# Moving the first batch's Wv transpose and value projection into the prologue, with placeholder uses in the step schedule and scores issued before transposes

A Trainium2 kernel in raw Bass, reviewed for correctness before it was run.

## The reference

~~~python
import numpy as np
import jax
import jax.numpy as jnp
def _softmax(x, axis=-1):
    return jax.nn.softmax(x, axis=axis)
def _gelu(x):
    return jax.nn.gelu(x, approximate=True)
def _silu(x):
    return jax.nn.silu(x)
def _sigmoid(x):
    return jax.nn.sigmoid(x)
def _layernorm(x, axis=-1, eps=1e-05):
    m = jnp.mean(x, axis=axis, keepdims=True)
    v = jnp.var(x, axis=axis, keepdims=True)
    return (x - m) / jnp.sqrt(v + eps)
def _scatter_add(tgt, idx, src, axis=0):
    return tgt.at[idx].add(src)
def _segment_sum(src, seg, n):
    return jax.ops.segment_sum(src, seg, n)
kernel_name = 'mk_flamingo_gated_d1_seqx_r4_e9f7d0'
def setup_inputs(seed: int=0):
    np.random.seed(seed)
    _w = jnp.asarray
    def _rec_inputs():
        import jax
        import jax.numpy as jnp
        _rk = jax.random.key(seed)
        x = -0.0002928 + 1 * jax.random.normal(jax.random.fold_in(_rk, 1), (4, 512, 256), jnp.float32)
        _lenS = 512 - jax.random.randint(jax.random.fold_in(_rk, 7), (4,), 0, max(1, 512 // 4) + 1, jnp.int32)
        _lenS2 = 512 - jax.random.randint(jax.random.fold_in(_rk, 8), (4,), 0, max(1, 512 // 4) + 1, jnp.int32)
        _ctx_1024P = jax.random.normal(jax.random.fold_in(_rk, 11), (4, 16, 256), jnp.float32)
        _ctx_1024c = jax.random.dirichlet(jax.random.fold_in(_rk, 511), 0.3 * jnp.ones((16,), jnp.float32), (4, 512))
        _ctx_1024t = jnp.einsum('bsk,bkd->bsd', _ctx_1024c, _ctx_1024P)
        _ctx_1024t = _ctx_1024t * jax.lax.rsqrt(jnp.mean(jnp.square(_ctx_1024t)) + 1e-12) * 0.953939
        ctx_1024 = -1.39393e-06 + 0.999914 * (_ctx_1024t + 0.3 * jax.random.normal(jax.random.fold_in(_rk, 611), (4, 512, 256), jnp.float32))
        _validS = jnp.arange(512)[None, :] < _lenS[:, None]
        _validS2 = jnp.arange(512)[None, :] < _lenS2[:, None]
        _causal = jnp.tril(jnp.ones((512, 512), dtype=bool))
        mask_Bx1xSxS2_ik1 = jnp.where(jnp.broadcast_to(_validS2[:, None, None, :], (4, 1, 512, 512)), 1, 0).astype(jnp.int32)
        _g = jax.random.normal(jax.random.fold_in(_rk, 9001), (2, 1), jnp.float32)
        _g = jnp.sign(_g) * jnp.maximum(jnp.abs(_g), 1.0) + (_g == 0) * 1.0
        g_xattn = _g[0]
        g_ffn = _g[1]
        return (x, ctx_1024, mask_Bx1xSxS2_ik1, g_xattn, g_ffn)
    x, ctx_1024, mask_Bx1xSxS2_ik1, g_xattn, g_ffn = _rec_inputs()
    def _L0_xattn_setup():
        import jax, jax.numpy as jnp
        import numpy as np
        B, S, E, H = (2, 512, 256, 16)
        D = E // H
        key = jax.random.key(seed)
        ks = jax.random.split(key, 14)
        inp = {'query': jax.random.normal(ks[0], (B, S, E), jnp.float32), 'key': jax.random.normal(ks[1], (B, S, E), jnp.float32), 'value': jax.random.normal(ks[2], (B, S, E), jnp.float32), 'adj': jax.random.normal(ks[3], (S, S), jnp.float32), 'mask': jax.random.randint(ks[4], (B, 1, S, S), 0, 2, jnp.int32)}
        sc = 1.0 / np.sqrt(E)
        inp['Wq'] = jax.random.normal(ks[5], (E, E), jnp.float32) * sc
        inp['bq'] = jax.random.normal(ks[6], (E,), jnp.float32) * sc
        inp['Wk'] = jax.random.normal(ks[7], (E, E), jnp.float32) * sc
        inp['bk'] = jax.random.normal(ks[8], (E,), jnp.float32) * sc
        inp['Wv'] = jax.random.normal(ks[9], (E, E), jnp.float32) * sc
        inp['bv'] = jax.random.normal(ks[10], (E,), jnp.float32) * sc
        inp['Wo'] = jax.random.normal(ks[11], (E, E), jnp.float32) * sc
        inp['bo'] = jax.random.normal(ks[12], (E,), jnp.float32) * sc
        return inp
    _L0_xattn_all = _L0_xattn_setup()
    _L0_xattn_in = {k: v for k, v in _L0_xattn_all.items() if k in ('adj', 'Wq', 'bq', 'Wk', 'bk', 'Wv', 'bv', 'Wo', 'bo')}
    del _L0_xattn_all
    def _L0_ffn_setup():
        import jax, jax.numpy as jnp
        import numpy as np
        B, S, H, E, DFF = (4, 1024, 256, 8, 1024)
        key = jax.random.key(seed)
        k0, k1, k2, k3 = jax.random.split(key, 4)
        hidden_states = jax.random.normal(k0, (B, S, H), dtype=jnp.float32)
        gate_w = jax.random.normal(k1, (E, H), dtype=jnp.float32) * 0.02
        w1 = jax.random.normal(k2, (E, H, DFF), dtype=jnp.float32) * 0.02
        b1 = jnp.zeros((E, DFF), dtype=jnp.float32)
        w2 = jax.random.normal(k3, (E, DFF, H), dtype=jnp.float32) * 0.02
        b2 = jnp.zeros((E, H), dtype=jnp.float32)
        return {'hidden_states': hidden_states, 'gate_w': gate_w, 'w1': w1, 'b1': b1, 'w2': w2, 'b2': b2}
    _L0_ffn_all = _L0_ffn_setup()
    _L0_ffn_in = {k: v for k, v in _L0_ffn_all.items() if k in ('gate_w', 'w1', 'b1', 'w2', 'b2')}
    del _L0_ffn_all
    return {'x': x, 'ctx_1024': ctx_1024, 'mask_Bx1xSxS2_ik1': mask_Bx1xSxS2_ik1, 'g_xattn': g_xattn, 'g_ffn': g_ffn, 'L0_xattn_adj': _L0_xattn_in['adj'], 'L0_xattn_Wq': _L0_xattn_in['Wq'], 'L0_xattn_bq': _L0_xattn_in['bq'], 'L0_xattn_Wk': _L0_xattn_in['Wk'], 'L0_xattn_bk': _L0_xattn_in['bk'], 'L0_xattn_Wv': _L0_xattn_in['Wv'], 'L0_xattn_bv': _L0_xattn_in['bv'], 'L0_xattn_Wo': _L0_xattn_in['Wo'], 'L0_xattn_bo': _L0_xattn_in['bo'], 'L0_ffn_gate_w': _L0_ffn_in['gate_w'], 'L0_ffn_w1': _L0_ffn_in['w1'], 'L0_ffn_b1': _L0_ffn_in['b1'], 'L0_ffn_w2': _L0_ffn_in['w2'], 'L0_ffn_b2': _L0_ffn_in['b2']}
def reference(x, ctx_1024, mask_Bx1xSxS2_ik1, g_xattn, g_ffn, L0_xattn_adj, L0_xattn_Wq, L0_xattn_bq, L0_xattn_Wk, L0_xattn_bk, L0_xattn_Wv, L0_xattn_bv, L0_xattn_Wo, L0_xattn_bo, L0_ffn_gate_w, L0_ffn_w1, L0_ffn_b1, L0_ffn_w2, L0_ffn_b2):
    import jax
    import jax.numpy as jnp
    def _L0_xattn_ref(query, key, value, adj, mask, Wq, bq, Wk, bk, Wv, bv, Wo, bo):
        import jax, jax.numpy as jnp
        import numpy as np
        B, S, E, H = (2, 512, 256, 16)
        D = E // H
        b, s, _ = query.shape
        def heads(x, W, bias):
            y = jnp.einsum('bse,ef->bsf', x, W.T) + bias
            return y.reshape(b, s, H, D).transpose(0, 2, 1, 3)
        Q = heads(query, Wq, bq)
        K = heads(key, Wk, bk)
        V = heads(value, Wv, bv)
        scores = jnp.einsum('bhqd,bhkd->bhqk', Q, K) / jnp.sqrt(jnp.float32(D))
        scores = scores + adj[None, None, :, :]
        scores = jnp.where(mask == 0, jnp.float32(-jnp.inf), scores)
        weights = jax.nn.softmax(scores, axis=-1)
        out = jnp.einsum('bhqk,bhkd->bhqd', weights, V)
        out = out.transpose(0, 2, 1, 3).reshape(b, s, E)
        return jnp.einsum('bse,ef->bsf', out, Wo.T) + bo
    def _L0_ffn_ref(hidden_states, gate_w, w1, b1, w2, b2):
        import jax, jax.numpy as jnp
        import numpy as np
        B, S, H, E, DFF = (4, 1024, 256, 8, 1024)
        b, s, h = hidden_states.shape
        x = hidden_states.reshape(-1, h)
        gate_logits = x @ gate_w.T
        gate_probs = jax.nn.softmax(gate_logits, axis=-1)
        expert_idx = jnp.argmax(gate_probs, axis=-1)
        expert_w = jnp.take_along_axis(gate_probs, expert_idx[:, None], axis=1)[:, 0]
        out = jnp.zeros_like(x)
        n_experts = w1.shape[0]
        for e in range(n_experts):
            ye = jax.nn.relu(x @ w1[e] + b1[e]) @ w2[e] + b2[e]
            sel = (expert_idx == e)[:, None]
            out = out + jnp.where(sel, ye * expert_w[:, None], 0.0)
        return out.reshape(b, s, h)
    x = x + jnp.tanh(g_xattn[0]) * _L0_xattn_ref(_layernorm(x, axis=-1), ctx_1024, ctx_1024, L0_xattn_adj, mask_Bx1xSxS2_ik1, L0_xattn_Wq, L0_xattn_bq, L0_xattn_Wk, L0_xattn_bk, L0_xattn_Wv, L0_xattn_bv, L0_xattn_Wo, L0_xattn_bo)
    x = x + jnp.tanh(g_ffn[0]) * _L0_ffn_ref(_layernorm(x, axis=-1), L0_ffn_gate_w, L0_ffn_w1, L0_ffn_b1, L0_ffn_w2, L0_ffn_b2)
    return x
_drawn_inputs = setup_inputs
def setup_inputs(seed=0):
    import zlib
    import numpy as np
    out = dict(_drawn_inputs(seed))
    spreads = {'L0_ffn_b1': (0.0, 0.8), 'L0_ffn_b2': (0.0, 0.445)}
    factors = {'L0_xattn_bq': 5.13, 'L0_xattn_bk': 8.0}
    for name, (base, spread) in spreads.items():
        noise = np.random.default_rng([zlib.crc32(name.encode()), seed]).standard_normal(out[name].shape)
        drawn = base * np.exp(spread * noise) if base else spread * noise
        out[name] = jnp.asarray(drawn.astype(out[name].dtype))
    for name, factor in factors.items():
        out[name] = (out[name] * factor).astype(out[name].dtype)
    return out
~~~

## The kernel before

This version passed the check below.

Parts that the change does not touch are left out, as marked.

~~~python
from contextlib import ExitStack
import concourse.bass as bass
from concourse import mybir
ALU = mybir.AluOpType
ACT = mybir.ActivationFunctionType
AX = mybir.AxisListType
F32 = mybir.dt.float32
BF16 = mybir.dt.bfloat16
I32 = mybir.dt.int32
ds = bass.ds
P = 128
EPS = 1e-5
SHUT = 1e28
BIG = 3e38
K_PARTS = (3, 3, 2)
PAIRS = sum(K_PARTS)
def build(nc, x, ctx_in, mask, g_xattn, g_ffn, adj, Wq, bq, Wk, bk, Wv, bv, Wo, bo,
          gate_w, w1, b1, w2, b2, out):
    B, S, E = x.shape
    X, _, DFF = w1.shape
    D = P // PAIRS
    H = E // D
    QT = S // P
    EC = E // P
    FC = DFF // P
    TOK = B * S
    NT = TOK // P
    SLOTS = NT + X - 1
    SLOTS_R = SLOTS + SLOTS % 2
    KNOWN = TOK - TOK // B
    EARLY = -(-(KNOWN - X * (P - 1)) // P)
    LATE = SLOTS - EARLY
    LATE_R = SLOTS_R - EARLY
    EROWS = 5
    EOUT = 4
    assert LATE % 2 == 0
    HG = 4
    ENTRY = 8
    NG = H // HG
    QH = 2
    GROUPS = QH * NG
    QPG = QT // QH
    TPG = QPG * HG
    TILES = GROUPS * TPG
    HALF = S // QH
    VW = 32
    HALF_ORDER = (0, 2, 1, 3)
    NQ = P // (HG * D)
    assert (D, H, E, S, NQ) == (16, 16, 256, 512, 2)
    NB = 6
    NS = 3
    NTB = 2
    LT = 4
    LE = 4
    LP = LE + 1
    LO = LP + QT
    LAG = LO + 1
    FIRST_ACT = (5, 3, 0, 0)
    ACT_SHIFTS = (3, 6)
    LAST_ACT_SHIFTS = (60, 63)
    def shift_on_act(n, last):
        return n % 8 in ACT_SHIFTS or last and n in LAST_ACT_SHIFTS
    def act_shifts(n, last=False):
        return sum(1 for i in range(n) if shift_on_act(i, last))
    def pool_shifts(n, last=False):
        return n - act_shifts(n, last)
    def before(n, bufs):
        t = n % TILES
        if t >= bufs:
            return n - bufs
        if n < TILES:
            return None
        return n - t - 1 - (TILES - 1 - t) % bufs
    PRO = ["Wq", "Wk", "small", "next x", "next x", "next ctx", "next ctx", "next q", "next k", "next q", "next k",
           "Wv", "bv", "Wo", "bias", "gate"]
    PRE = len(PRO)
    FIRST_NEXT = PRO.index("next x")
    NEXT = 8
    TAIL_A = [(16, "heads", 0), (18, "heads", 1), (23, "turn", 0), (25, "turn", 1), (29, "out", 0),
              (33, "out", 1), (38, "normed", 0), (41, "normed", 1), (44, "gate", (0, 1)), (51, "rank", 0)]
    USES = sorted([(10, "values", 0), (11, "values", 1)] + TAIL_A
                  + [(12, "next x", 0), (14, "next x", 1), (17, "next ctx", 0), (22, "next ctx", 1),
                     (19, "next q", 0), (26, "next k", 0), (30, "next q", 1), (35, "next k", 1)]
                  + [(43, "heads", 2), (46, "heads", 3), (49, "turn", 2), (52, "turn", 3), (53, "out", 2),
                     (55, "out", 3), (61, "normed", 2), (66, "gate", (2,)), (65, "normed", 3),
                     (68, "gate", (3,))], key=lambda use: use[0])
    LAST_USES = sorted([(10, "values", 0), (11, "values", 1), (13, "heads", 0), (14, "heads", 1), (16, "turn", 0),
                        (18, "turn", 1), (20, "out", 0), (22, "out", 1), (27, "normed", 0), (29, "normed", 1),
                        (31, "gate", (0, 1)), (39, "rank", 0), (45, "heads", 2), (46, "heads", 3), (48, "turn", 2),
                        (50, "turn", 3), (52, "out", 2), (55, "out", 3), (60, "normed", 2), (62, "gate", (2,)),
                        (65, "normed", 3), (67, "gate", (3,))], key=lambda use: use[0])
    LAST_TAIL = [("heads", 0), ("heads", 1), ("rank", 0), ("turn", 0), ("turn", 1), ("out", 0), ("out", 1),
                 ("normed", 0), ("normed", 1), ("gate", (0, 1)), ("rank", 1)]
    RANKED = ((0, 2), (2, 4))
    FIRST_RANK = (68, 70, 71, 72)
    NEXT_USES = [(k, w, a) for k, w, a in USES if w.startswith("next")]
    ACT_AT, VE_AT, ACT_QK_AT, VE_QK_AT = 1, 1, 2, 3
    OUT_STATS_AT = VE_AT + 1
    OUT_RSTD = ({32: 0, 38: 1, 54: 2, 59: 3}, {23: 0, 25: 1, 55: 2, 59: 3})
    ROW_STEPS = ({36: 0, 39: 1, 58: 2, 63: 3}, {25: 0, 27: 1, 57: 2, 61: 3})
    SHIFT_STEP, EXP_STEP, PICK_STEPS = (45, 33), (46, 34), ((47, 48, 52), (35, 36, 37))
    STATS_STEPS, RSTD_STEP, NORM_STEPS = (61, 63, 64, 65), 65, (69, 68, 72, 73)
    CAST_STEPS = {n + VE_QK_AT + 1: (i, w, a) for i, (n, w, a) in enumerate(USES)
                  if w in ("next q", "next k")}
    SPLIT_STEPS = {n + 1: use for n, use in CAST_STEPS.items()}
    SLOT_STEPS, SCATTERED_STEP = ((52, 60, 62, 68), (41, 43, 46, 47)), (72, 60)
    TABLE_STEPS = (41, 42, 43, 44, 45, 48, 49, 50, 51, 52, 65, 66)
    INDEX_STEP, NORMED_STEPS = TILES - 5, (TILES - 5, TILES - 2)
    ABS_STEPS = {29: 0, 33: 1, 40: 2, 45: 3}
    SHUT_STEPS = {31: 0, 37: 1, 47: 2, 46: 3}
    FIRST_ABS_STEPS, FIRST_SHUT_STEPS = {1: 2, 4: 3}, {2: 2, 5: 3}
    MASK_STEPS, LATE_MASK_STEPS = {42: 0, 44: 1}, {17: 2, 13: 3}
    WV_STEP, BV_STEP, WO_STEP, BIAS_STEP, GATE_STEP, FIRST_NORM_STEPS = 3, 4, 6, 8, 9, (2, 3, 4, 5)
    assert min(USES)[0] >= LAG and max(USES)[0] + 3 < LAG + TILES
    PER = len(USES)
    LAST_SHIFT = len(LAST_USES) - PER
    assert PER % 2 == 0 and len(NEXT_USES) == NEXT
    def at_step(uses, n):
        return [(i, w, a) for i, (k, w, a) in enumerate(uses) if k == n]
    def ready(b, i):
        return b * PER + (PRE + i + 1)
    def free(b, i):
        return b * (PER // 2) + (PRE + i) // 2
    def first_next(j):
        return FIRST_NEXT + j - PRE
    def setup_at(what):
        return PRO.index(what) - PRE
    with ExitStack() as st:
        def sb(name, shape, dt=F32):
            return st.enter_context(nc.sbuf_tensor(name, shape, dt))
        def sem(name):
            return st.enter_context(nc.semaphore(name))
# ... lines 133 to 227 left out
        bank = [st.enter_context(nc.psum_tensor(f"bank{i}", [P, 512], F32)) for i in range(8)]
        sc_bank, tr_bank, pv_bank, sp_bank = bank[0:NS], bank[NS:NS + NTB], bank[5], bank[6:8]
        x1_d = nc.dram_tensor("x1_d", [TOK + 1, E], F32, kind="Internal").ap()
        xn_d = nc.dram_tensor("xn_d", [TOK + 1, E], F32, kind="Internal").ap()
        slot_d = nc.dram_tensor("slot_d", [X * TOK + P, ENTRY], I32, kind="Internal").ap()
# ... lines 233 to 282 left out
        def wait_apart(eng, s, value):
            eng.wait_ge(s, value)
            eng.sem_inc(s_waited[eng is nc.vector], 1)
        FIRST = 16 * 2 * PAIRS
        STACKED = NQ * FIRST
# ... lines 288 to 454 left out
        def _(po):
# ... lines 456 to 508 left out
            def cast(b, i, t, m):
                wait_apart(po, s_md[i % 2], free(b, i) + 1)
                po.tensor_copy(parts[:, t, 1, m], rest[:]).then_inc(s_p1, 1)
            def split(t, m, nxt):
# ... lines 513 to 669 left out
        def _(pe):
            def bank_free(b, i):
                k = PRE + i
                if b > 0 or k >= 2:
                    pe.wait_ge(s_md[k % 2], free(b, i))
                return sp_bank[k % 2]
            pe.wait_ge(s_const, 3)
            def turn_w(w, i):
                pe.wait_ge(s_wraw[w], 16)
                o = bank_free(0, i)
                for k in range(EC):
                    for m in range(EC):
                        mm = pe.transpose(o[:, k * E + m * P:k * E + (m + 1) * P],
                                          wraw[:, w, m, k * P:(k + 1) * P], ident[:])
                mm.then_inc(s_m, 1)
            def keep_busy(n, o=bank[0]):
                for _ in range(n):
                    pe.matmul(o[:, 0:2 * P], ones[:], ident[:].bitcast(BF16), start=True, stop=True)
# ... lines 688 to 695 left out
            pe.transpose(o[:, 0:nr], rowsm, ident[0:nr, 0:nr])
            pe.transpose(o[:, nr:nr + nq], rowsp.rearrange("c g d h -> c (g d h)"), ident[0:nq, 0:nq]).then_inc(s_m, 1)
            def turn_in(b, i, src, k):
                o = bank_free(b, i)
                for t in range(QT):
                    mm = pe.transpose(o[:, t * P:(t + 1) * P], src[:, t, k * P:(k + 1) * P], ident[:])
                mm.then_inc(s_m, 1)
            def project(b, i, w, src, m, k):
                o = bank_free(b, i) if k == 0 else sp_bank[i % 2]
                mm = pe.matmul(o[:], wT[:, w, k, m * P:(m + 1) * P], src[:, k],
                               start=k == 0, stop=k == EC - 1)
                if k == EC - 1:
                    mm.then_inc(s_m, 1)
            def next_use(b, i, what, k, nxt):
                if what == "next x":
# ... lines 711 to 725 left out
            def next_rest(b, i, what, k):
                if what == "next q":
                    project(b, i, 0, xT, k, 1)
                if what == "next k":
                    project(b, i, 1, cT, k, 1)
            def values(b, i, h):
                o = bank_free(b, i)
                for t in range(2):
                    for k in range(EC):
                        mm = pe.matmul(o[:, t * E:(t + 1) * E], cT[:, k, (2 * h + t) * P:(2 * h + t + 1) * P],
                                       wT[:, 2, k], start=k == 0, stop=k == EC - 1)
                mm.then_inc(s_m, 1)
            def tail_use(b, i, what, k):
                if what == "rank":
                    t0, t1 = (0, QT) if b < B else RANKED[k]
                    pe.wait_ge(r_oh, b + k + 1)
                    o = bank_free(b, i)
                    for t in range(t0, t1):
                        pe.matmul(o[:, QT * X:(QT + 1) * X], ones[:], onehot[:, t], start=t == t0,
# ... lines 745 to 747 left out
                    for t in range(t0, t1 - 1):
                        for t2 in range(t + 1, t1):
                            mm = pe.matmul(o[:, t2 * X:(t2 + 1) * X], ones[:], onehot[:, t], start=False,
                                           stop=t == t1 - 2)
                    mm.then_inc(s_m, 1)
                    return
                if what == "gate":
                    pe.wait_ge(t_x2T, b * 4 + k[-1] + 1)
                    o = bank_free(b, i)
                    for j, kk in enumerate(k):
                        for c in range(EC):
                            mm = pe.matmul(o[:, j * X:(j + 1) * X], x2T[:, kk % 2, c], gateT[:, c],
                                           start=c == 0, stop=c == EC - 1)
                    mm.then_inc(s_m, 1)
                    return
                u = k % 2
                if what == "heads":
                    o = bank_free(b, i)
                    for a in range(NG):
                        mm = pe.transpose(o[:, a * P:(a + 1) * P], o_sb[:, a, int(k < 2), u * P:(u + 1) * P],
                                          ident[:])
                if what == "turn":
                    pe.wait_ge(t_attn, b * 4 + k + 1)
                    o = bank_free(b, i)
                    for c in range(EC):
                        mm = pe.transpose(o[:, c * P:(c + 1) * P], attn[:, u, c * P:(c + 1) * P], ident[:])
                if what == "out":
                    pe.wait_ge(t_atT, b * 4 + k + 1)
                    if b == 0 and k == 0:
                        pe.wait_ge(s_bias, 7)
                        pe.wait_ge(t_ones, 6)
                    o = bank_free(b, i)
                    pe.matmul(o[:, 0:E], pick[:], bias3[:], start=True, stop=False)
                    for c in range(EC):
                        mm = pe.matmul(o[:, 0:E], atT[:, u, c], wT[:, 3, c], start=False, stop=c == EC - 1)
                if what == "normed":
                    pe.wait_ge(t_row, b * 4 + k + 1)
                    o = bank_free(b, i)
                    for c in range(EC):
                        mm = pe.transpose(o[:, c * P:(c + 1) * P], rows[:, u, E + c * P:E + (c + 1) * P],
                                          ident[:])
                mm.then_inc(s_m, 1)
            def scores(b, par, n):
                g, qt, q2, h, j = tile_of(n)
                m = n % TILES % NS
                if before(n, NS) is not None:
                    pe.wait_ge(s_masked, b * TILES + (before(n, NS) + 1))
                q = stack[:, par, 0, place_of(h), qt * P:(qt + 1) * P].rearrange("p o q -> p (o q)")
                k = stack[:, par, 1, place_of(h), :].rearrange("p o q -> p (o q)")
                pe.matmul(sc_bank[m][:], q, k, start=True, stop=True).then_inc(s_score, 1)
            def transposes(b, n):
                last = b == B - 1
                if shift_on_act(n, last):
                    pe.wait_ge(s_shact, b * act_shifts(TILES) + act_shifts(n + 1, last))
                else:
                    pe.wait_ge(s_shpool, b * pool_shifts(TILES) + pool_shifts(n + 1, last))
                if n >= NTB:
                    pe.wait_ge(s_cact, b * TILES + (n - NTB + 1))
                for c in range(QT):
                    mm = pe.transpose(tr_bank[n % NTB][:, c * P:(c + 1) * P], prob[:, n % TILES % NB, c * P:(c + 1) * P],
                                      ident[:])
                mm.then_inc(s_trans, 1)
            def weigh(b, g, c):
                if c == 0:
                    pe.wait_ge(s_cact, b * TILES + TPG * (g + 1))
                    pe.wait_ge(s_osb, b * GROUPS + (g + 2))
                hg = heads_of(g)
                for j in range(HG):
                    mm = pe.matmul(pv_bank[32 * j:32 * j + 32, (g % 2) * HALF:(g % 2 + 1) * HALF],
                                   vals[:, c, hg * HG + j, :], pt[:, g % 2, c, j, :],
                                   start=c == 0, stop=c == QT - 1)
                if c == QT - 1:
                    mm.then_inc(s_pv, 1)
            def step(b, n, uses, last=False):
                if LT <= n and (n < TILES + LT or not last):
                    transposes(b, n - LT)
                if n < TILES or not last:
                    if n < NG * TPG and n % TPG == 0 and b == 0:
                        pe.wait_ge(s_first[n // TPG], FIRST)
                    if n == TILES:
                        pe.wait_ge(s_stack, b * STACKED + STACKED)
                    scores(b, ds((b + n // TILES) % 2, 1), n)
                if n >= LP + TPG and (n - LP) % TPG in (0, 2):
                    g, c = divmod(n - LP - TPG, TPG)
                    if g == 0 and c == 0:
                        pe.wait_ge(s_v, b * 2 + 2)
                    weigh(b, g, c)
                    weigh(b, g, c + 1)
                for i, what, k in at_step(uses, n - 1):
                    if what.startswith("next"):
                        next_rest(b, i, what, k)
                for i, what, k in at_step(uses, n):
                    if what == "heads" and k == 2:
                        pe.wait_ge(s_osb, b * GROUPS + (NG + 2))
                    if what == "values":
                        values(b, i, k)
                    elif what.startswith("next"):
                        next_use(b, i, what, k, b + 1)
                    else:
                        tail_use(b, i, what, k)
            keep_busy(8)
            for j, (n, what, k) in enumerate(NEXT_USES):
                next_use(0, first_next(j), what, k, 0)
                next_rest(0, first_next(j), what, k)
            pe.wait_ge(s_parts, 2)
            keep_busy(46)
            pe.wait_ge(s_issued, 1)
            keep_busy(12)
            pe.wait_ge(t_ones, 2)
            for n in range(LAG):
                step(0, n, USES)
                if n < LT:
                    keep_busy(5, pv_bank)
                if n == WV_STEP:
                    turn_w(2, setup_at("Wv"))
                if n == BV_STEP:
                    pe.wait_ge(s_bcast, 64)
                    o = bank_free(0, setup_at("bv"))
                    for c in range(EC):
                        mm = pe.transpose(o[:, c * P:(c + 1) * P], bvb[:, c * P:(c + 1) * P], ident[:])
                    mm.then_inc(s_m, 1)
                if n == WO_STEP:
                    turn_w(3, setup_at("Wo"))
                if n == BIAS_STEP:
                    for w in ("bv", "Wo"):
                        pe.wait_ge(s_md[setup_at(w) % 2], free(0, setup_at(w)) + 1)
                    o = bank_free(0, setup_at("bias"))
                    for c in range(EC):
                        mm = pe.matmul(o[:, 0:E], bvT[:, c], wT[:, 3, c], start=c == 0, stop=c == EC - 1)
                    mm.then_inc(s_m, 1)
                if n == GATE_STEP:
                    pe.wait_ge(s_gatew, 16)
                    o = bank_free(0, setup_at("gate"))
                    for k in range(EC):
                        mm = pe.transpose(o[:, k * X:(k + 1) * X], gate_r[:, k * P:(k + 1) * P], ident[0:X, 0:X])
                    mm.then_inc(s_m, 1)
            for b in range(B - 1):
                for n in range(LAG, LAG + TILES):
                    step(b, n, USES)
            def early_turn(s):
                pe.wait_ge(e_row[s % EROWS], 16 * (s // EROWS + 1))
                for k in range(EC):
                    mm = pe.transpose(xg_bank(s % 2)[:, k * P:(k + 1) * P],
                                      erow[s % EROWS][1][:, k * P:(k + 1) * P], ident[:])
                mm.then_inc(f_xt, 1)
# ... lines 893 to 903 left out
            def tail_free(use):
                i = LAST_TAIL.index(use) + LAST_SHIFT
                assert i % 2 == int(use[0] == "gate")
                return free(B, i) + 1
            def early_y(s, half):
                u = s % 2
                e = pe.value_load(eid[0:1, s:s + 1], min_val=0, max_val=X - 1)
                if half == 0:
                    pe.wait_ge(f_tmp, (1, 3, 3, 3, 4)[s])
                    if s in (2, 3):
                        pe.wait_ge(s_md[s % 2 ^ 1], tail_free(("gate", (0, 1)) if s == 2 else ("rank", 1)))
                    pe.wait_ge(r_w2, 16 * X)
                for c in range(half * FC // 2, (half + 1) * FC // 2):
# ... lines 917 to 921 left out
            def last_tail(what, k):
                tail_use(B, LAST_TAIL.index((what, k)) + LAST_SHIFT, what, k)
            for n in range(LAG, TILES + LT):
                step(B - 1, n, LAST_USES, True)
            pe.wait_ge(s_masked, B * TILES)
# ... lines 927 to 948 left out
            early_hidden(2, 0)
            last_tail("gate", (0, 1))
            early_hidden(2, 1)
            early_y(1, 0)
# ... lines 953 to 997 left out
        def _(act):
            def turned_w(w, i):
                act.wait_ge(s_m, ready(0, i))
                act.activation(wT[:, w], sp_bank[i % 2][:].rearrange("p (k f) -> p k f", k=EC), ACT.Copy,
                               ).then_inc(s_md[i % 2], 1)
            def turned_heads(w, i):
                act.wait_ge(s_m, ready(0, i))
                act.activation(wT[:, w].rearrange("p k (g d h) -> p (k g) h d", g=E // (HG * D), d=D),
                               sp_bank[i % 2][:].rearrange("p (g h d) -> p g h d", h=HG, d=D), ACT.Copy,
                               scale=float(D) ** -0.5 if w == 0 else 1.0).then_inc(s_md[i % 2], 1)
            turned_heads(0, setup_at("Wq"))
            act.wait_ge(s_small, 48)
            act.activation(rowsp.rearrange("c g d h -> c g h d"), rowsq.rearrange("c (g h d) -> c g h d", h=HG, d=D),
                           ACT.Copy).then_inc(s_perm, 1)
            turned_heads(1, setup_at("Wk"))
            small = setup_at("small")
            act.wait_ge(s_m, ready(0, small))
            act.activation(colsm[:], sp_bank[small % 2][:, 0:X * FC + 2 * EC], ACT.Copy).then_inc(s_tg, 1)
            act.wait_ge(s_tg, 1)
            act.activation(bqc, bqc, ACT.Copy, scale=float(D) ** -0.5).then_inc(s_md[small % 2], 1)
            act.wait_ge(s_md[small % 2], free(0, small) + 1)
            def next_use(b, i, what, k, nxt):
                o = sp_bank[i % 2]
                act.wait_ge(s_m, ready(b, i))
                if what in ("next x", "next ctx"):
                    dst = xT if what == "next x" else cT
                    act.activation(dst[:, k], o[:], ACT.Copy).then_inc(s_xT, 1)
                    act.wait_ge(s_xT, nxt * 4 + (1 if what == "next x" else 3) + k)
                    act.sem_inc(s_md[i % 2], 1)
                else:
                    t = int(what == "next k")
# ... lines 1029 to 1033 left out
                    act.activation(parts[:, t, 0, k], o[:], ACT.Identity,
                                   bias=(bqc, bkc)[t][:, k:k + 1]).then_inc(s_p0, 1)
            def values(b, i, h):
                act.wait_ge(s_m, ready(b, i))
                if b == 0 and h == 0:
                    act.wait_ge(s_vinit, 2)
                act.activation(vals[:, 2 * h:2 * h + 2, :, 0:D], sp_bank[i % 2][:].rearrange("p (t h d) -> p t h d", t=2, d=D),
                               ACT.Copy).then_inc(s_v, 1)
                act.wait_ge(s_v, b * 2 + h + 1)
                act.sem_inc(s_md[i % 2], 1)
            def tail_use(b, i, what, k):
                if what not in ("turn", "normed"):
                    return
                act.wait_ge(s_m, ready(b, i))
                dst, done = (atT, t_atT) if what == "turn" else (x2T, t_x2T)
                act.activation(dst[:, k % 2], sp_bank[i % 2][:, 0:E].rearrange("p (k q) -> p k q", k=EC),
                               ACT.Copy).then_inc(done, 1)
                act.wait_ge(done, b * 4 + k + 1)
                act.sem_inc(s_md[i % 2], 1)
            def route_exp(call, t0=0, t1=QT):
                act.wait_ge(r_sub, call + 1)
                act.activation(logit[:, t0:t1], logit[:, t0:t1], ACT.Exp).then_inc(r_exp, 1)
            def take_abs(b, qt):
                if qt == 0:
                    act.wait_ge(s_mask, b * 16 + 16)
                act.activation(maski[:, qt].bitcast(F32), maski[:, qt], ACT.Abs).then_inc(s_abs, 1)
            def shut_out(b, qt):
                act.wait_ge(s_abs, b * QT + qt + 1)
                act.activation(maski[:, qt].bitcast(F32), maski[:, qt].bitcast(F32), ACT.Relu, scale=-SHUT,
                               bias=shut[:]).then_inc(s_penal, 1)
            def step(b, n, uses, last=False):
                c = n - LE
                if 0 <= c and (c < TILES or not last):
                    g, qt, q2, h, j = tile_of(c)
                    act.wait_ge(s_trans, b * TILES + c + 1)
                    if c >= 2 * TPG:
                        act.wait_ge(s_pv, b * GROUPS + (c // TPG - 1))
                    act.activation(pt[:, g % 2, :, j, q2 * P:(q2 + 1) * P],
                                   tr_bank[c % NTB][:].rearrange("p (c q) -> p c q", c=QT),
                                   ACT.Exp).then_inc(s_cact, 1)
                if n >= LO + TPG and (n - LO) % TPG == 0:
                    g = (n - LO) // TPG - 1
                    act.wait_ge(s_pv, b * GROUPS + g + 1)
                    act.activation(o_sb[:, heads_of(g), g // NG], pv_bank[:, (g % 2) * HALF:(g % 2 + 1) * HALF],
                                   ACT.Copy).then_inc(s_osb, 1)
                if n in ABS_STEPS and not last:
                    take_abs(b + 1, ABS_STEPS[n])
                if n in SHUT_STEPS and not last:
                    shut_out(b + 1, SHUT_STEPS[n])
                for i, what, k in at_step(uses, n - ACT_AT):
                    if what in ("next x", "next ctx"):
                        next_use(b, i, what, k, b + 1)
                    elif what == "values":
                        values(b, i, k)
                    elif not what.startswith("next"):
                        tail_use(b, i, what, k)
                for i, what, k in at_step(uses, n - ACT_QK_AT):
                    if what in ("next q", "next k"):
                        next_use(b, i, what, k, b + 1)
                if n == EXP_STEP[last]:
                    route_exp(b)
                k = n - 1
                if k >= 0 and (k < TILES or not last) and shift_on_act(k, last):
                    m = k % TILES % NB
                    act.wait_ge(s_masked, b * TILES + k + 1)
                    act.activation(prob[:, m], prob[:, m], ACT.Identity, scale=-1.0,
                                   bias=negmax[:, m:m + 1]).then_inc(s_shact, 1)
            act.wait_ge(s_half, 2)
            for j, (n, what, k) in enumerate(NEXT_USES):
                next_use(0, first_next(j), what, k, 0)
                if (what, k) == ("next ctx", 1):
                    take_abs(0, 0)
                    shut_out(0, 0)
                if (what, k) == ("next k", 0):
                    take_abs(0, 1)
                    shut_out(0, 1)
                if (what, k) == ("next q", 1):
                    act.wait_ge(s_parts, 2)
                    stack_in(act, ds(0, 1), 1, 0, 0, 1, range(FIRST_ACT[0]), s_first[0])
            stack_in(act, ds(0, 1), 1, 1, 0, 1, range(FIRST_ACT[1]), s_first[1])
            for n in range(LAG):
                step(0, n, USES)
                if n in FIRST_ABS_STEPS:
                    take_abs(0, FIRST_ABS_STEPS[n])
                if n in FIRST_SHUT_STEPS:
                    shut_out(0, FIRST_SHUT_STEPS[n])
                if n == WV_STEP:
                    turned_w(2, setup_at("Wv"))
                if n == BV_STEP:
                    bv_use = setup_at("bv")
                    act.wait_ge(s_m, ready(0, bv_use))
                    act.activation(bvT.rearrange("p c q -> p (c q)"), sp_bank[bv_use % 2][:, 0:EC * P], ACT.Copy
                                   ).then_inc(s_md[bv_use % 2], 1)
                if n == WO_STEP:
                    turned_w(3, setup_at("Wo"))
                if n == GATE_STEP:
                    gate = setup_at("gate")
                    act.wait_ge(s_m, ready(0, gate))
                    act.activation(gateT[:].rearrange("p k x -> p (k x)"), sp_bank[gate % 2][:, 0:EC * X],
                                   ACT.Copy).then_inc(s_md[gate % 2], 1)
                    act.wait_ge(s_bcast, 64)
                    act.activation(tg[:], gr[:], ACT.Tanh).then_inc(s_tg, 1)
            for b in range(B - 1):
                for n in range(LAG, LAG + TILES):
                    step(b, n, USES)
            def turned_rows(s, u):
                act.wait_ge(f_xt, s + 1)
                act.activation(xgT[:, u], xg_bank(u).rearrange("p (k q) -> p k q", k=EC),
                               ACT.Copy).then_inc(f_xgT, 1)
            def hidden(s, u, e, half):
                act.wait_ge(f_h, s * FC + (half + 1) * (FC // 2))
                for c in range(half * FC // 2, (half + 1) * FC // 2):
                    act.activation(hT[:, u, c], h_bank(u, c), ACT.Relu, bias=b1c[:, ds(e * FC + c, 1)]
                                   ).then_inc(f_hT, 1)
            def expert_of(s):
                return act.value_load(eid[0:1, ds(s, 1)], min_val=0, max_val=X - 1)
            def last_tail(what, k):
                tail_use(B, LAST_TAIL.index((what, k)) + LAST_SHIFT, what, k)
# ... lines 1152 to 1182 left out
            def expert(j, v, last=False):
                u = (v + EARLY) % 2
                e = act.value_load(eid[0:1, ds(j + EARLY, 1)], min_val=0, max_val=X - 1)
                for half in range(2):
                    hidden(j + EARLY, u, e, half)
                if not last:
                    turned_rows(j + (EARLY + 1), 1 - u)
            act.wait_ge(r_eid, 1)
# ... lines 1191 to 1197 left out
        def _(ve):
# ... lines 1199 to 1207 left out
            def next_use(b, i, what, m, nxt):
                if what not in ("next q", "next k"):
                    return
                t = int(what == "next k")
                k = 2 * m + t + 1
                ve.wait_ge(s_p0, nxt * 4 + k)
                if nxt > 0 or k > 1:
                    ve.wait_ge(s_parts, nxt * 4 + (k - 1))
                ve.scalar_tensor_tensor(out=rest[:], in0=sp_bank[i % 2][:], scalar=(bqc, bkc)[t][:, m:m + 1],
                                        in1=parts[:, t, 0, m], op0=ALU.add, op1=ALU.subtract
                                        ).then_inc(s_md[i % 2], 1)
            def tail_use(b, i, what, k):
                o = sp_bank[i % 2]
                if what == "heads":
                    u = k % 2
                    o4 = o[:].rearrange("p (h w) -> p h w", w=VW)
                    ve.wait_ge(s_m, ready(b, i))
                    ve.reciprocal(rinv[:, u], o4[:, :, D]).then_inc(t_rinv, 1)
                    ve.wait_ge(t_rinv, b * 4 + k + 1)
# ... lines 1227 to 1231 left out
                if what == "out":
                    u = k % 2
                    r = rows[:, u]
                    ve.wait_ge(s_m, ready(b, i))
                    ve.wait_ge(t_x[u], b * 32 + (8 * (k - u) + 16))
                    if b == 0 and k == 0:
# ... lines 1238 to 1241 left out
                if what == "gate":
                    ve.wait_ge(s_m, ready(b, i))
                    t = (k[0] + 2) % 4
                    ve.tensor_copy(logit[:, t:t + len(k), :].rearrange("p t x -> p (t x)"),
                                   o[:, 0:len(k) * X]).then_inc(s_md[i % 2], 1)
                if what == "rank":
                    ve.wait_ge(s_m, ready(b, i))
                    if b < B:
                        place_tokens(b, i, o, b)
                    else:
                        if k == 1:
                            first = LAST_TAIL.index(("rank", 0)) + LAST_SHIFT
                            ve.wait_ge(s_md[first % 2], free(B, first) + 1)
                        place_tokens(b, i, o, b + k, *RANKED[k])
                        place_rest(b, b + k, *RANKED[k])
# ... lines 1257 to 1273 left out
            ROUTE_LINKS = 9
# ... lines 1275 to 1280 left out
            def route_shift(b, gates, call, t0=0, t1=QT):
                for i in gates:
                    ve.wait_ge(s_md[i % 2], free(b, i) + 1)
                Links.k = 0
                link(ve.tensor_reduce(mx[:, t0:t1], logit[:, t0:t1], AX.X, ALU.max), call)
# ... lines 1286 to 1305 left out
            def place_tokens(b, i, o, call, t0=0, t1=QT):
                ve.tensor_tensor(place[:, t0:t1], o[:, t0 * X:t1 * X].rearrange("p (t x) -> p t x", x=X),
                                 per_expert(region[:], t1 - t0), ALU.add).then_inc(r_mx, 1)
                ve.wait_ge(r_mx, call + 1)
                ve.tensor_tensor(region[:], region[:], o[:, QT * X:(QT + 1) * X], ALU.add).then_inc(s_md[i % 2], 1)
            def place_rest(b, call, t0=0, t1=QT):
                ve.tensor_tensor(place[:, t0:t1], place[:, t0:t1], onehot[:, t0:t1], ALU.mult).then_inc(r_st, 1)
# ... lines 1313 to 1437 left out
            small = setup_at("small")
            ve.wait_ge(s_md[small % 2], free(0, small) + 1)
            for j, (n, what, m) in enumerate(NEXT_USES):
                i = first_next(j)
                next_use(0, i, what, m, 0)
                if what in ("next q", "next k"):
                    t = int(what == "next k")
                    ve.wait_ge(s_md[i % 2], free(0, i) + 1)
                    ve.tensor_copy(parts[:, t, 1, m], rest[:]).then_inc(s_p1, 1)
                    ve.wait_ge(s_p1, 2 * m + t + 1)
# ... lines 1448 to 1452 left out
            def join_bias(i):
                ve.wait_ge(s_m, ready(0, i))
                ve.wait_ge(s_bcast, 64)
                ve.tensor_tensor(bob[:], bob[:], sp_bank[i % 2][:, 0:E], ALU.add).then_inc(s_bias, 1)
# ... lines 1457 to 1521 left out
            def then(ins):
# ... lines 1523 to 1525 left out
                ve.wait_ge(r_dve, linked)
            ve.wait_ge(s_md[last_rank % 2], free(B, last_rank) + 1)
            then(ve.tensor_tensor(cnt[:], region[:], region0[:], ALU.subtract))
            then(ve.tensor_tensor(cmp_t[:], cnt[:].rearrange("p (x o) -> p x o", o=1).to_broadcast([P, X, NT]),
# ... lines 1530 to 1570 left out
_INS = ["x", "ctx_1024", "mask_Bx1xSxS2_ik1", "g_xattn", "g_ffn", "L0_xattn_adj", "L0_xattn_Wq",
        "L0_xattn_bq", "L0_xattn_Wk", "L0_xattn_bk", "L0_xattn_Wv", "L0_xattn_bv", "L0_xattn_Wo",
        "L0_xattn_bo", "L0_ffn_gate_w", "L0_ffn_w1", "L0_ffn_b1", "L0_ffn_w2", "L0_ffn_b2"]
def kernel(**inputs):
# ... lines 1575 to 1579 left out
    for name in _INS:
        a = np.ascontiguousarray(inputs[name])
        arrays[f"in_{name}"] = a
        args.append(nc.dram_tensor(f"in_{name}", a.shape, mybir.dt.from_np(a.dtype), kind="ExternalInput").ap())
    shape = inputs["x"].shape
    out = nc.dram_tensor("out_y", shape, F32, kind="ExternalOutput").ap()
# ... lines 1586 to 1589 left out
~~~

## The change

The change takes batch 0's Wv transposition and both value projections out of the attention steps. They now run in the prologue, where TensorE previously ran filler matmuls to stay warm. Three uses of the shared `sp_bank` pair move or are added in `PRO`. The old "values" entries of `USES` become pure semaphore hand-offs for `b == 0`, so the counts of later batches are unchanged. Each step now issues its score matmul before the transposes of an older tile, so the masking engine gets its input sooner.

~~~diff
--- before.py
+++ after.py
@@ -71,10 +71,11 @@
         if n < TILES:
             return None
         return n - t - 1 - (TILES - 1 - t) % bufs
     PRO = ["Wq", "Wk", "small", "next x", "next x", "next ctx", "next ctx", "next q", "next k", "next q", "next k",
-           "Wv", "bv", "Wo", "bias", "gate"]
+           "Wv", "values 0", "values 1", "bv", "Wo", "bias", "gate"]
     PRE = len(PRO)
+    FILL = (20, 8, 12)
     FIRST_NEXT = PRO.index("next x")
     NEXT = 8
     TAIL_A = [(16, "heads", 0), (18, "heads", 1), (23, "turn", 0), (25, "turn", 1), (29, "out", 0),
               (33, "out", 1), (38, "normed", 0), (41, "normed", 1), (44, "gate", (0, 1)), (51, "rank", 0)]
@@ -818,16 +819,16 @@
                                    start=c == 0, stop=c == QT - 1)
                 if c == QT - 1:
                     mm.then_inc(s_pv, 1)
             def step(b, n, uses, last=False):
-                if LT <= n and (n < TILES + LT or not last):
-                    transposes(b, n - LT)
                 if n < TILES or not last:
                     if n < NG * TPG and n % TPG == 0 and b == 0:
                         pe.wait_ge(s_first[n // TPG], FIRST)
                     if n == TILES:
                         pe.wait_ge(s_stack, b * STACKED + STACKED)
                     scores(b, ds((b + n // TILES) % 2, 1), n)
+                if LT <= n and (n < TILES + LT or not last):
+                    transposes(b, n - LT)
                 if n >= LP + TPG and (n - LP) % TPG in (0, 2):
                     g, c = divmod(n - LP - TPG, TPG)
                     if g == 0 and c == 0:
                         pe.wait_ge(s_v, b * 2 + 2)
@@ -838,9 +839,12 @@
                         next_rest(b, i, what, k)
                 for i, what, k in at_step(uses, n):
                     if what == "heads" and k == 2:
                         pe.wait_ge(s_osb, b * GROUPS + (NG + 2))
-                    if what == "values":
+                    if what == "values" and b == 0:
+                        bank_free(b, i)
+                        pe.sem_inc(s_m, 1)
+                    elif what == "values":
                         values(b, i, k)
                     elif what.startswith("next"):
                         next_use(b, i, what, k, b + 1)
                     else:
@@ -849,18 +853,22 @@
             for j, (n, what, k) in enumerate(NEXT_USES):
                 next_use(0, first_next(j), what, k, 0)
                 next_rest(0, first_next(j), what, k)
             pe.wait_ge(s_parts, 2)
-            keep_busy(46)
+            turn_w(2, setup_at("Wv"))
+            keep_busy(FILL[0])
+            wv = setup_at("Wv")
+            pe.wait_ge(s_md[wv % 2], free(0, wv) + 1)
+            for h in range(2):
+                values(0, setup_at("values %d" % h), h)
+            keep_busy(FILL[1])
             pe.wait_ge(s_issued, 1)
-            keep_busy(12)
+            keep_busy(FILL[2])
             pe.wait_ge(t_ones, 2)
             for n in range(LAG):
                 step(0, n, USES)
                 if n < LT:
                     keep_busy(5, pv_bank)
-                if n == WV_STEP:
-                    turn_w(2, setup_at("Wv"))
                 if n == BV_STEP:
                     pe.wait_ge(s_bcast, 64)
                     o = bank_free(0, setup_at("bv"))
                     for c in range(EC):
@@ -1082,8 +1090,11 @@
                     shut_out(b + 1, SHUT_STEPS[n])
                 for i, what, k in at_step(uses, n - ACT_AT):
                     if what in ("next x", "next ctx"):
                         next_use(b, i, what, k, b + 1)
+                    elif what == "values" and b == 0:
+                        act.wait_ge(s_m, ready(b, i))
+                        act.sem_inc(s_md[i % 2], 1)
                     elif what == "values":
                         values(b, i, k)
                     elif not what.startswith("next"):
                         tail_use(b, i, what, k)
@@ -1110,16 +1121,17 @@
                 if (what, k) == ("next q", 1):
                     act.wait_ge(s_parts, 2)
                     stack_in(act, ds(0, 1), 1, 0, 0, 1, range(FIRST_ACT[0]), s_first[0])
             stack_in(act, ds(0, 1), 1, 1, 0, 1, range(FIRST_ACT[1]), s_first[1])
+            turned_w(2, setup_at("Wv"))
+            for h in range(2):
+                values(0, setup_at("values %d" % h), h)
             for n in range(LAG):
                 step(0, n, USES)
                 if n in FIRST_ABS_STEPS:
                     take_abs(0, FIRST_ABS_STEPS[n])
                 if n in FIRST_SHUT_STEPS:
                     shut_out(0, FIRST_SHUT_STEPS[n])
-                if n == WV_STEP:
-                    turned_w(2, setup_at("Wv"))
                 if n == BV_STEP:
                     bv_use = setup_at("bv")
                     act.wait_ge(s_m, ready(0, bv_use))
                     act.activation(bvT.rearrange("p c q -> p (c q)"), sp_bank[bv_use % 2][:, 0:EC * P], ACT.Copy
~~~

## The check

The check is the build for the chip, then a run in the instruction-level simulator with its race detector on. The run must end, and the outputs must be finite and agree with the reference within bounds. The ways it can end:

A. it passes
B. a data race: two accesses to the same memory (SBUF, PSUM or DRAM) that nothing orders, a PSUM bank conflict among them
C. a semaphore race: a wait that different increments can meet, or an increment or clear that is not ordered with a wait and can change what the wait sees
D. deadlock or hang: instructions wait on each other for ever, whether the build finds the cycle, the simulator stops, or the run times out
E. NaN or inf turns up in an output or on the way
F. wrong values: finite, but they differ from the reference by more than the check allows
G. a read of memory that was never written or still holds another tile's data, or an access out of bounds
H. the build refuses the kernel: no space, an operand or instruction that the hardware rules do not allow, or a check of the builder such as low-precision accumulation
I. the chip stops the program with an error

## The review, before the run

**Numbering of the shared banks.** `PRE` goes from 16 to 18 and stays even, so `sp_bank[i % 2]` and `sp_bank[k % 2]` still agree. The new order is Wv = 11, values = 12 and 13, bv = 14, Wo = 15, bias = 16, gate = 17. PE issues them in that order, and ACT handles all but bias in the same order. The bias wait on bv and Wo asks for 8 on each `s_md`, which is right. `ready` and `free` are derived from `PRE`, so the visible later waits shift together.

**Early Wv and values.**
- `turn_w(2, ...)` waits `s_md[1] >= 5`, the release of use 9.
- `pe.wait_ge(s_md[wv % 2], free(0, wv) + 1)` is `s_md[1] >= 6`, so `wT[:, 2]` is written before it is read.
- values 0 waits `s_md[0] >= 6`, the release of use 10. values 1 waits `s_md[1] >= 6`.
- `cT` was released by ACT only after `act.wait_ge(s_xT, ...)`, and both context uses (5 and 7) are covered.
- `s_v` still reaches 2 in batch 0 and 4 in batch 1, so `weigh` and the waits in `values` hold. `vals` is not rewritten until batch 1.

**Deadlock.** ACT now waits `s_vinit >= 2` before its step 0 instead of at step 11. The initialiser is not shown. If it came after several masked tiles, ACT would stall the exponentials and everything would stop. An early memset is more likely. `s_wraw[2]` and `s_issued` are similar unseen dependencies.

**Scores before transposes.** Within a batch, score n waits for tile n-3 to be masked, which needs at most the transposes of tile n-9. That gives no cycle. At the batch boundary tile 64 reuses `prob` slot 0 from tile 60. Transposes 60 used to precede score 64 and now follow it. This is safe if VectorE waits on `s_trans` through `before(n, NB)`, but that code is not visible. If it relied on `s_score` alone, this would be a data race.

**Filler matmuls.** `keep_busy` still writes `bank[0]` before score 0, all on PE. This is safe.

**Placeholder uses, the least trusted place.** For `b == 0` PE runs `bank_free(b, i)` and then `pe.sem_inc(s_m, 1)`. A bare increment runs on the sequencer. The Trainium skill's "PSUM — Partial Sum Buffer" page says such an increment does not wait for earlier matmuls to complete, only for their dispatch. The kernel respects this elsewhere: ACT does `act.wait_ge(s_v, ...)` before `act.sem_inc(s_md[i % 2], 1)`.

The first placeholder is use 18, at step 10:
- Its `bank_free` waits `s_md[0] >= 9`, the release of use 16 (bias).
- The use directly before it is 17, the gate transposes of step 9 on the other bank. Their `mm.then_inc(s_m, 1)` should take `s_m` from 17 to 18.
- PE's other waits in step 10 are `s_masked >= 8`, `s_shact >= 2` and `s_cact >= 5`. All come from tiles whose PE work precedes the gate. `s_md[0] >= 9` depends on the bias matmul, not on the gate transposes.

So nothing shown orders completion of the gate transposes before this increment. ACT's `act.wait_ge(s_m, ready(0, gate))` asks for 18. The gate's own increment can meet it, and so can the placeholder's if it fires first. ACT would then copy `gateT` from `sp_bank[1]` too early. In practice the transposes are probably long finished, so values would likely come out right. An ordering checker can still object.

The second placeholder, use 19, waits `s_md[1] >= 9`. That is the gate's release by ACT, so it is ordered. ACT's own bare increments of `s_md` follow waits on `s_m` and touch no data.

**Numerics and shapes.** The matmuls and operands are the same as before. Nothing here changes values, bounds or build rules.

Whether the failure appears depends on the detector separating a sequencer increment from matmul completion on one engine. The same-engine waits throughout this kernel suggest that it does.

Chances: A 35%, B 10%, C 43%, D 7%, E 1%, F 2%, G 1%, H 1%, I 0%.

Forecast: C

## The result

The version failed with a semaphore race.

~~~text
SemaphoreRace: Activation (I-6573) waits for semaphore $107 m >= 18, which can be met by PE (I-2310) (incremented it to 18) and also by PE (I-2320) (incremented it to 19): on hardware the wait may pass after either.
~~~

## The repair

A later version passed the same check. Against the failing version:

~~~diff
--- before.py
+++ after.py
@@ -835,20 +835,19 @@
                     weigh(b, g, c)
                     weigh(b, g, c + 1)
                 for i, what, k in at_step(uses, n - 1):
                     if what.startswith("next"):
                         next_rest(b, i, what, k)
                 for i, what, k in at_step(uses, n):
                     if what == "heads" and k == 2:
                         pe.wait_ge(s_osb, b * GROUPS + (NG + 2))
                     if what == "values" and b == 0:
-                        bank_free(b, i)
-                        pe.sem_inc(s_m, 1)
+                        pe.matmul(bank_free(b, i)[:, 0:X], ones[:], ones[:, 0:X], start=True, stop=True).then_inc(s_m, 1)
                     elif what == "values":
                         values(b, i, k)
                     elif what.startswith("next"):
                         next_use(b, i, what, k, b + 1)
                     else:
                         tail_use(b, i, what, k)
             keep_busy(8)
             for j, (n, what, k) in enumerate(NEXT_USES):
                 next_use(0, first_next(j), what, k, 0)
~~~

## Why

**The fault.** For batch 0 the old "values" entries of `USES` became placeholders on TensorE's queue:

`bank_free(b, i)`
`pe.sem_inc(s_m, 1)`

The increment stands alone and is attached to no matmul. Every other use shown raises `s_m` with a `.then_inc(s_m, 1)` on a matmul or transpose, which fires when that matmul or transpose completes. The Trainium skill's "PSUM — Partial Sum Buffer" page says that an increment on a sequencer instruction waits only for the dispatch of earlier engine instructions, not for their completion. So the two kinds of increment on one semaphore need not land in program order.

**The arithmetic.** `PRE` is now 18.
- "gate" is entry 17 of `PRO`, so `ready(0, gate)` is 18. Its transposes, issued at `GATE_STEP = 9`, take `s_m` from 17 to 18.
- `LAG` is 10. The next use is `(10, "values", 0)`, use 18, whose bare increment takes `s_m` to 19.
- ACT reads the gate's bank after `act.wait_ge(s_m, ready(0, gate))`, that is `s_m >= 18`.

These are the numbers in the message: a wait for 18, one PE increment to 18 and another to 19. If the bare increment lands first, it brings `s_m` to 18 while the gate transposes are unfinished, and ACT's wait passes.

**Why no wait orders the two.** Between them in step 10, PE waits for the following:
- `s_masked >= 8`, for score 10.
- `s_shact >= 2` and `s_cact >= 5`, for the transposes of tile 6. ACT produces both before its gate wait: the shift of tile 6 in step 7, and the exponential of tile 4 in step 8.
- `s_md[0] >= 9`, in `bank_free`, which is the release of use 16 (bias) on the other bank.

None of these follows from completion of the gate transposes.

The second placeholder, use 19, is different. Its `bank_free` waits for `s_md[1] >= 9`, and the ninth release of that bank is ACT's gate copy, which itself follows the wait for 18.

**The repair.** One statement replaces the two lines:

`pe.matmul(bank_free(b, i)[:, 0:X], ones[:], ones[:, 0:X], start=True, stop=True).then_inc(s_m, 1)`

The increment now belongs to a matmul. The skill's "TensorE: Matmul & The Clock Gate" page states that matmuls start and complete in program order, and PE transposes are matmuls. The increment to 19 therefore cannot precede the one to 18. This cures the ordering and does not merely quiet the check.

The extra matmul writes X = 8 columns of a bank that `bank_free` has just found released. Nothing in the code shown reads what it writes. The next use of that bank waits for the release ACT gives after seeing this use's `s_m` value.

**What has nothing to do with it.** The repair leaves everything else in the change alone, and that version passed. So these were not faults under the check:
- the early Wv and value work
- the `FILL` counts
- scores issued before transposes
- ACT's own placeholder, `act.wait_ge(s_m, ready(b, i))` followed by `act.sem_inc(s_md[i % 2], 1)`

ACT's bare increments are ordered because PE's `bank_free` has already waited for the previous release of the same `s_md` before it raises `s_m`.

Another alternative, not run, keeps the bare increment of use 18 but makes PE first wait for the gate's release, `s_md[1] >= 9`. That would stall PE on ACT.

The evidence does not settle how wide the window is. The tool names instruction numbers rather than lines, so the match to gate and placeholder rests on the counts above.

## On a chip

It could do harm: by the skill's PSUM page, a sequencer increment may fire while earlier matmuls are in flight. ACT could then copy `gateT` from `sp_bank[1]` too early and spoil the expert routing, or read the bank while TensorE writes it, which that page lists as a bank collision error. How often the timing would allow this is not run.

## The review in hindsight

The review named the cause and chose the right letter. The deciding step was to treat `pe.sem_inc(s_m, 1)` as a sequencer increment and then list PE's waits in step 10, finding that "nothing shown orders completion of the gate transposes before this increment". It gave the gate's increment to 18 and the wait for 18, both of which the tool later printed. It also cleared use 19 correctly through `s_md[1] >= 9`.

One gap is in the reason given for ACT's side: the bare increments "follow waits on `s_m` and touch no data". The PE increment touched no data either, so that half does not tell the two apart. The wait on `s_m` orders ACT's increments because `bank_free` on PE waits for the previous `s_md` release before `s_m` is raised, which the review did not say. That can be read from the code.

"In practice the transposes are probably long finished" had no line or measurement behind it.

## What to carry to other kernels

When real work is replaced by a placeholder that only keeps semaphore counts in step, check what kind of increment the placeholder makes. A bare increment on an engine's sequencer may overtake the completion increment of a matmul issued earlier on the same semaphore. For each such increment, find every earlier increment of that semaphore that may still be pending and a wait that proves it has landed. If there is none and the earlier increments come from the same engine, as here, attach the increment to an instruction of that engine that completes in order after them.
